# Bookkeeping of the third layer's group pipeline: tables and tokens shared by the interaction, squaring and projection steps

A Trainium2 kernel in raw Bass, reviewed for correctness before it was run.

## The reference

~~~python
import numpy as np
import jax
import jax.numpy as jnp
def _softmax(x, axis=-1):
    return jax.nn.softmax(x, axis=axis)
def _gelu(x):
    return jax.nn.gelu(x, approximate=True)
def _silu(x):
    return jax.nn.silu(x)
def _sigmoid(x):
    return jax.nn.sigmoid(x)
def _layernorm(x, axis=-1, eps=1e-05):
    m = jnp.mean(x, axis=axis, keepdims=True)
    v = jnp.var(x, axis=axis, keepdims=True)
    return (x - m) / jnp.sqrt(v + eps)
def _scatter_add(tgt, idx, src, axis=0):
    return tgt.at[idx].add(src)
def _segment_sum(src, seg, n):
    return jax.ops.segment_sum(src, seg, n)
kernel_name = 'mk_gnn_resnorm_d4_gnn_r32_740c87'
def setup_inputs(seed: int=0):
    np.random.seed(seed)
    _w = jnp.asarray
    def _rec_inputs():
        import jax
        import jax.numpy as jnp
        _gk = jax.random.key(seed)
        x = -0.0002117 + 1 * jax.random.normal(jax.random.fold_in(_gk, 1), (3125, 256), jnp.float32)
        _s = jax.random.randint(jax.random.fold_in(_gk, 2), (25000,), 0, 3125, jnp.int32)
        _d = jax.random.randint(jax.random.fold_in(_gk, 3), (25000,), 0, 3125, jnp.int32)
        _loop = jnp.arange(3125, dtype=jnp.int32)
        src = jnp.concatenate([_s, _d, _loop])
        dst = jnp.concatenate([_d, _s, _loop])
        _o = jnp.argsort(dst, stable=True)
        src = src[_o]
        dst = dst[_o]
        edge_weight = jax.random.uniform(jax.random.fold_in(_gk, 13), (53125,), jnp.float32, 0.0, 1)
        return (x, src, dst, edge_weight)
    x, src, dst, edge_weight = _rec_inputs()
    def _L0_gnn_setup():
        import jax, jax.numpy as jnp
        import numpy as np
        N_NODES = 3125
        def sage_conv(x, edge_index, Wl, bl, Wr):
            src, dst = (edge_index[0], edge_index[1])
            msg = x[src]
            agg = jax.ops.segment_sum(msg, dst, num_segments=N_NODES)
            cnt = jax.ops.segment_sum(jnp.ones((edge_index.shape[1],), x.dtype), dst, num_segments=N_NODES)
            agg = agg / jnp.maximum(cnt, 1.0)[:, None]
            return agg @ Wl.T + bl + x @ Wr.T
        key = jax.random.key(seed)
        ks = jax.random.split(key, 8)
        d_in, d_hid, d_out, E = (256, 512, 256, 10000)
        s = lambda k, shape, fan: jax.random.normal(k, shape, jnp.float32) * (1.0 / np.sqrt(fan))
        return {'x': jax.random.normal(ks[0], (N_NODES, d_in), jnp.float32), 'edge_index': jax.random.randint(ks[1], (2, E), 0, N_NODES, dtype=jnp.int64), 'W1l': s(ks[2], (d_hid, d_in), d_in), 'b1l': jnp.zeros((d_hid,), jnp.float32), 'W1r': s(ks[3], (d_hid, d_in), d_in), 'W2l': s(ks[4], (d_out, d_hid), d_hid), 'b2l': jnp.zeros((d_out,), jnp.float32), 'W2r': s(ks[5], (d_out, d_hid), d_hid)}
    _L0_gnn_all = _L0_gnn_setup()
    _L0_gnn_in = {k: v for k, v in _L0_gnn_all.items() if k in ('W1l', 'b1l', 'W1r', 'W2l', 'b2l', 'W2r')}
    del _L0_gnn_all
    def _L1_gnn_setup():
        import jax, jax.numpy as jnp
        import numpy as np
        N_NODES = 3125
        NNZ = 100000
        DIM = 256
        HOPS = 3
        key = jax.random.key(seed)
        ks = jax.random.split(key, 8)
        m = jax.random.normal(ks[0], (N_NODES, DIM), dtype=jnp.float32)
        vals = jax.random.uniform(ks[1], (NNZ,), dtype=jnp.float32)
        scale = 1.0 / np.sqrt(DIM)
        Wn = jax.random.normal(ks[2], (HOPS, DIM, DIM), dtype=jnp.float32) * scale
        bn = jax.random.normal(ks[3], (HOPS, DIM), dtype=jnp.float32) * 0.01
        Ws = jax.random.normal(ks[4], (HOPS, DIM, DIM), dtype=jnp.float32) * scale
        bs = jax.random.normal(ks[5], (HOPS, DIM), dtype=jnp.float32) * 0.01
        rows = jax.random.randint(ks[6], (NNZ,), 0, N_NODES, dtype=jnp.int64)
        cols = jax.random.randint(ks[7], (NNZ,), 0, N_NODES, dtype=jnp.int64)
        return {'m': m, 'vals': vals, 'Wn': Wn, 'bn': bn, 'Ws': Ws, 'bs': bs, 'rows': rows, 'cols': cols}
    _L1_gnn_all = _L1_gnn_setup()
    _L1_gnn_in = {k: v for k, v in _L1_gnn_all.items() if k in ('Wn', 'bn', 'Ws', 'bs')}
    del _L1_gnn_all
    def _L2_gnn_setup():
        import jax, jax.numpy as jnp
        import numpy as np
        N_NODES = 25000
        N_EDGES = 12500
        D = 256
        key = jax.random.key(seed)
        k1, k2, k3, k4, k5 = jax.random.split(key, 5)
        feat = jax.random.normal(k1, (N_NODES, D), dtype=jnp.float32)
        src = jax.random.randint(k2, (N_EDGES,), 0, N_NODES, dtype=jnp.int32)
        dst = jax.random.randint(k3, (N_EDGES,), 0, N_NODES, dtype=jnp.int32)
        a = float(np.sqrt(6.0 / (D + D)))
        W1 = jax.random.uniform(k4, (D, D), minval=-a, maxval=a, dtype=jnp.float32)
        W2 = jax.random.uniform(k5, (D, D), minval=-a, maxval=a, dtype=jnp.float32)
        b = jnp.zeros((D,), dtype=jnp.float32)
        return {'feat': feat, 'W1': W1, 'W2': W2, 'b': b, 'src': src, 'dst': dst}
    _L2_gnn_all = _L2_gnn_setup()
    _L2_gnn_in = {k: v for k, v in _L2_gnn_all.items() if k in ('W1', 'W2', 'b')}
    del _L2_gnn_all
    def _L3_gnn_setup():
        import jax, jax.numpy as jnp
        import numpy as np
        N, E = (50000, 25000)
        IN_DIM, HEADS, OUT_DIM = (256, 8, 32)
        NEG_SLOPE = 0.2
        LN_EPS = 1e-05
        key = jax.random.key(seed)
        ks = jax.random.split(key, 8)
        HC = HEADS * OUT_DIM
        x = jax.random.normal(ks[0], (N, IN_DIM), dtype=jnp.float32)
        edge_index = jax.random.randint(ks[1], (2, E), 0, N, dtype=jnp.int32)
        W = jax.random.normal(ks[2], (IN_DIM, HC), dtype=jnp.float32) / np.sqrt(IN_DIM)
        att_src = jax.random.normal(ks[3], (HEADS, OUT_DIM), dtype=jnp.float32) / np.sqrt(OUT_DIM)
        att_dst = jax.random.normal(ks[4], (HEADS, OUT_DIM), dtype=jnp.float32) / np.sqrt(OUT_DIM)
        bias = jnp.zeros((HC,), dtype=jnp.float32)
        ln_gamma = jnp.ones((HC,), dtype=jnp.float32)
        ln_beta = jnp.zeros((HC,), dtype=jnp.float32)
        return {'x': x, 'edge_index': edge_index, 'W': W, 'att_src': att_src, 'att_dst': att_dst, 'bias': bias, 'ln_gamma': ln_gamma, 'ln_beta': ln_beta}
    _L3_gnn_all = _L3_gnn_setup()
    _L3_gnn_in = {k: v for k, v in _L3_gnn_all.items() if k in ('W', 'att_src', 'att_dst', 'bias', 'ln_gamma', 'ln_beta')}
    del _L3_gnn_all
    return {'x': x, 'src': src, 'dst': dst, 'edge_weight': edge_weight, 'L0_gnn_W1l': _L0_gnn_in['W1l'], 'L0_gnn_b1l': _L0_gnn_in['b1l'], 'L0_gnn_W1r': _L0_gnn_in['W1r'], 'L0_gnn_W2l': _L0_gnn_in['W2l'], 'L0_gnn_b2l': _L0_gnn_in['b2l'], 'L0_gnn_W2r': _L0_gnn_in['W2r'], 'L1_gnn_Wn': _L1_gnn_in['Wn'], 'L1_gnn_bn': _L1_gnn_in['bn'], 'L1_gnn_Ws': _L1_gnn_in['Ws'], 'L1_gnn_bs': _L1_gnn_in['bs'], 'L2_gnn_W1': _L2_gnn_in['W1'], 'L2_gnn_W2': _L2_gnn_in['W2'], 'L2_gnn_b': _L2_gnn_in['b'], 'L3_gnn_W': _L3_gnn_in['W'], 'L3_gnn_att_src': _L3_gnn_in['att_src'], 'L3_gnn_att_dst': _L3_gnn_in['att_dst'], 'L3_gnn_bias': _L3_gnn_in['bias'], 'L3_gnn_ln_gamma': _L3_gnn_in['ln_gamma'], 'L3_gnn_ln_beta': _L3_gnn_in['ln_beta']}
def reference(x, src, dst, edge_weight, L0_gnn_W1l, L0_gnn_b1l, L0_gnn_W1r, L0_gnn_W2l, L0_gnn_b2l, L0_gnn_W2r, L1_gnn_Wn, L1_gnn_bn, L1_gnn_Ws, L1_gnn_bs, L2_gnn_W1, L2_gnn_W2, L2_gnn_b, L3_gnn_W, L3_gnn_att_src, L3_gnn_att_dst, L3_gnn_bias, L3_gnn_ln_gamma, L3_gnn_ln_beta):
    import jax
    import jax.numpy as jnp
    def _L0_gnn_ref(x, edge_index, W1l, b1l, W1r, W2l, b2l, W2r):
        import jax, jax.numpy as jnp
        import numpy as np
        N_NODES = 3125
        def sage_conv(x, edge_index, Wl, bl, Wr):
            src, dst = (edge_index[0], edge_index[1])
            msg = x[src]
            agg = jax.ops.segment_sum(msg, dst, num_segments=N_NODES)
            cnt = jax.ops.segment_sum(jnp.ones((edge_index.shape[1],), x.dtype), dst, num_segments=N_NODES)
            agg = agg / jnp.maximum(cnt, 1.0)[:, None]
            return agg @ Wl.T + bl + x @ Wr.T
        h = sage_conv(x, edge_index, W1l, b1l, W1r)
        h = jax.nn.relu(h)
        out = sage_conv(h, edge_index, W2l, b2l, W2r)
        return out
    def _L1_gnn_ref(m, vals, Wn, bn, Ws, bs, rows, cols):
        import jax, jax.numpy as jnp
        import numpy as np
        N_NODES = 3125
        NNZ = 100000
        DIM = 256
        HOPS = 3
        N = m.shape[0]
        hop_num = Wn.shape[0]
        H = m
        for i in range(hop_num):
            msg = H[cols] * vals[:, None]
            Hn = jax.ops.segment_sum(msg, rows, num_segments=N)
            Hn = Hn @ Wn[i].T + bn[i]
            Hs = H @ Ws[i].T + bs[i]
            H = Hn + Hs
            if i != hop_num - 1:
                H = jax.nn.elu(H)
        return H
    def _L2_gnn_ref(feat, W1, W2, b, src, dst):
        import jax, jax.numpy as jnp
        import numpy as np
        N_NODES = 25000
        N_EDGES = 12500
        D = 256
        n = feat.shape[0]
        ones = jnp.ones(src.shape[0], dtype=feat.dtype)
        out_deg = jnp.maximum(jax.ops.segment_sum(ones, src, num_segments=n), 1.0)
        in_cnt = jax.ops.segment_sum(ones, dst, num_segments=n)
        t1 = feat @ W1
        msg = t1[src] + feat[src] * feat[dst] @ W2
        scale = jnp.sqrt(out_deg[src]) * jnp.sqrt(out_deg[dst])
        msg = msg / scale[:, None]
        agg = jax.ops.segment_sum(msg, dst, num_segments=n)
        embed = jnp.where(in_cnt[:, None] > 0, t1 + agg, jnp.zeros_like(t1))
        embed = embed + b
        embed = jax.nn.leaky_relu(embed, negative_slope=0.01)
        norm = jnp.linalg.norm(embed, axis=1, keepdims=True)
        embed = embed / jnp.maximum(norm, 1e-12)
        return embed
    def _L3_gnn_ref(x, edge_index, W, att_src, att_dst, bias, ln_gamma, ln_beta):
        import jax, jax.numpy as jnp
        import numpy as np
        N, E = (50000, 25000)
        IN_DIM, HEADS, OUT_DIM = (256, 8, 32)
        NEG_SLOPE = 0.2
        LN_EPS = 1e-05
        n = x.shape[0]
        loop = jnp.arange(n, dtype=edge_index.dtype)
        src = jnp.concatenate([edge_index[0], loop])
        dst = jnp.concatenate([edge_index[1], loop])
        h = (x @ W).reshape(n, HEADS, OUT_DIM)
        a_src = jnp.einsum('nhc,hc->nh', h, att_src)
        a_dst = jnp.einsum('nhc,hc->nh', h, att_dst)
        e = jax.nn.leaky_relu(a_src[src] + a_dst[dst], NEG_SLOPE)
        m = jax.ops.segment_max(e, dst, num_segments=n)
        e = jnp.exp(e - m[dst])
        denom = jax.ops.segment_sum(e, dst, num_segments=n)
        alpha = e / (denom[dst] + 1e-16)
        out = jax.ops.segment_sum(h[src] * alpha[:, :, None], dst, num_segments=n)
        out = out.reshape(n, HEADS * OUT_DIM) + bias
        mu = jnp.mean(out, axis=-1, keepdims=True)
        var = jnp.mean(jnp.square(out - mu), axis=-1, keepdims=True)
        return ln_gamma * (out - mu) * jax.lax.rsqrt(var + LN_EPS) + ln_beta
    edge_index = jnp.stack([src, dst])
    x = _layernorm(x + _L0_gnn_ref(x, edge_index, L0_gnn_W1l, L0_gnn_b1l, L0_gnn_W1r, L0_gnn_W2l, L0_gnn_b2l, L0_gnn_W2r), axis=-1)
    x = _layernorm(x + _L1_gnn_ref(x, edge_weight, L1_gnn_Wn, L1_gnn_bn, L1_gnn_Ws, L1_gnn_bs, src, dst), axis=-1)
    x = _layernorm(x + _L2_gnn_ref(x, L2_gnn_W1, L2_gnn_W2, L2_gnn_b, src, dst), axis=-1)
    x = _layernorm(x + _L3_gnn_ref(x, edge_index, L3_gnn_W, L3_gnn_att_src, L3_gnn_att_dst, L3_gnn_bias, L3_gnn_ln_gamma, L3_gnn_ln_beta), axis=-1)
    return x
_drawn_inputs = setup_inputs
def setup_inputs(seed=0):
    import zlib
    import numpy as np
    out = dict(_drawn_inputs(seed))
    spreads = {'L0_gnn_b1l': (0.0, 0.1),
     'L0_gnn_b2l': (0.0, 0.1),
     'L2_gnn_b': (0.0, 2.0),
     'L3_gnn_bias': (0.0, 0.1),
     'L3_gnn_ln_gamma': (1.0, 0.2),
     'L3_gnn_ln_beta': (0.0, 0.1)}
    factors = {'L0_gnn_W1l': 2.672,
     'L1_gnn_bn': 41.855,
     'L1_gnn_bs': 30.834,
     'L3_gnn_att_src': 64.0,
     'L3_gnn_att_dst': 64.0}
    for name, (base, spread) in spreads.items():
        noise = np.random.default_rng([zlib.crc32(name.encode()), seed]).standard_normal(out[name].shape)
        drawn = base * np.exp(spread * noise) if base else spread * noise
        out[name] = jnp.asarray(drawn.astype(out[name].dtype))
    for name, factor in factors.items():
        out[name] = (out[name] * factor).astype(out[name].dtype)
    return out
~~~

## The kernel before

This version passed the check below.

Parts that the change does not touch are left out, as marked.

~~~python
from contextlib import ExitStack
import numpy as np
import concourse.bass as bass
from concourse import mybir
F32 = mybir.dt.float32
BF16 = mybir.dt.bfloat16
I32 = mybir.dt.int32
ALU = mybir.AluOpType
ACT = mybir.ActivationFunctionType
AX_X = mybir.AxisListType.X
P = 128
NODES = 3125
EDGES = 53125
DIM = 256
HIDDEN = 512
HOPS = 3
HEADS = 8
HEAD_DIM = DIM // HEADS
HEAD_ROW = HEAD_DIM + 1
ATT_ROW = HEADS * HEAD_ROW
NODE_TILES = -(-NODES // P)
TILES_AT_ONCE = 4
PADDED_NODES = NODE_TILES * P
LAST_ROWS = NODES - (NODE_TILES - 1) * P
WINDOWED_NODES = PADDED_NODES + P
EDGE_TILES = 416
PADDED_EDGES = EDGE_TILES * P
UNROLL = 8
RING_TURNS = 4
GROUP = 4
GROUPS = UNROLL // GROUP
TURNS = EDGE_TILES // UNROLL
GATHERED_TURNS = 22
CONTROL = UNROLL + GROUPS
SCAN_ROWS = P // HEADS
SCAN_TILES = EDGE_TILES // SCAN_ROWS
SCAN_LEN = SCAN_TILES * P
PAD_NODE = PADDED_NODES - 1
RECORD = 4
BIG = 1.0e30
LN_EPS = 1e-5
K_IN = DIM // P
K_HID = HIDDEN // P
class Program:
    ENGINES = ("pe", "dve", "act", "pool", "sp")
    def __init__(self, nc, stack):
        self.nc, self.stack = nc, stack
        self.queue = {e: [] for e in self.ENGINES}
        self.done = {e: stack.enter_context(nc.semaphore(f"done_{e}")) for e in self.ENGINES}
        self.count = {}
    def sem(self, name):
        return self.stack.enter_context(self.nc.semaphore(name))
    def op(self, e, fn, *waits, sem=None, by=1):
        sem = self.done[e] if sem is None else sem
        self.count[sem.name] = self.count.get(sem.name, 0) + by
        waits = [w for w in waits if w is not None]
        def emit(eng):
# ... lines 58 to 64 left out
    def last(self, e):
        return self.done[e], self.count.get(self.done[e].name, 0)
    def run(self, block):
        names = dict(pe=block.tensor, dve=block.vector, act=block.scalar, pool=block.gpsimd, sp=block.sync)
# ... lines 69 to 73 left out
def residual_gnn(nc, a, out):
    with ExitStack() as stack:
        pr = Program(nc, stack)
        def sb(name, shape, dt=F32):
            return stack.enter_context(nc.sbuf_tensor(name, shape, dt))
# ... lines 79 to 124 left out
        rdeg = sb("inverse_root_degree", [P, NODE_TILES])
        sq = sb("squares", [P, NODE_TILES])
        late, at = w_c[:, :, :, :, :].rearrange("p a b c d -> p (a b c d)"), [0]
        def part_of_late(n, pattern, **dims):
# ... lines 129 to 150 left out
        psum = [stack.enter_context(nc.psum_tensor(f"bank{i}", [P, 512], F32)) for i in range(8)]
        def dram(name, r, c):
            return nc.dram_tensor(name, (r, c), F32, kind="Internal").ap()
# ... lines 154 to 159 left out
        t_sort = nc.dram_tensor("table_edges_by_src", (PADDED_EDGES, RECORD), I32, kind="Internal").ap()
# ... lines 161 to 178 left out
        def bank():
# ... lines 180 to 182 left out
            i = turn[0] % 8
            return i, psum[i], reader.get(i)
        V = lambda fn, *w: pr.op("dve", fn, *w)
        A = lambda fn, *w: pr.op("act", fn, *w)
        T = lambda fn, *w: pr.op("pe", fn, *w)
# ... lines 188 to 254 left out
        TURN_BANK, OWN_BANK = 4, 5
        def edge_pass(table, ready, edges, width=DIM, planes=K_IN, count_in=False, count_out=False, after=None,
# ... lines 257 to 370 left out
            if count_out:
                T(lambda e: e.matmul(psum[7][:, 0:NODE_TILES], zeros_b[:, :], zeros_b[:, 0:NODE_TILES], start=True,
                                     stop=False, skip_group_check=True), c_zb, reader.get(7))
            def pe_turn(e, i, regs, ahead, here):
                e.load(regs, control[0:1, bass.ds(i * CONTROL + UNROLL, GROUPS)])
# ... lines 376 to 462 left out
        def sort_steps(started, records_ok):
            read, row_read, made = {}, {}, {}
            carry = first_place
            def count(g):
# ... lines 467 to 470 left out
                landed = pr.dma("act", s_src_row[b], row,
                                a["src_run"][0:1, 1 + g * UNROLL * P:1 + (g + 1) * UNROLL * P].broadcast_to([P, UNROLL * P]),
                                row_read.get(g - 2), (s_mm, UNROLL + passes[0] * EDGE_TILES))
                t = V(lambda e: e.tensor_tensor(
                    src_lo_hot[:, :, :], iota[:, :].unsqueeze(1).broadcast_to([P, UNROLL, P]),
                    src_lo[:, cols].unsqueeze(2).broadcast_to([P, UNROLL, P]), ALU.is_equal), started, made.get("counted"))
                hot = V(lambda e: e.tensor_tensor(
                    hi_hot[b][:, :, 0:NODE_TILES], iota[:, 0:NODE_TILES].unsqueeze(1).broadcast_to([P, UNROLL, NODE_TILES]),
# ... lines 479 to 482 left out
                for k in range(UNROLL):
                    t = written[k % 3] = V(lambda e, k=k: e.scalar_tensor_tensor(
                        out=unread[k % 3], in0=row[:, k * P:(k + 1) * P], scalar=src_f[:, g * UNROLL + k:g * UNROLL + k + 1],
                        in1=earlier, op0=ALU.is_equal, op1=ALU.mult,
                        accum_out=ranks[:, b * UNROLL + k:b * UNROLL + k + 1]), written[k % 3])
                row_read[g] = t
                blocks = psum[7][:, 0:(UNROLL + 1) * NODE_TILES].rearrange("p (k n) -> p k n", n=NODE_TILES)
                c = carry
                T(lambda e: e.matmul(blocks, ident[:, :], c.unsqueeze(1).broadcast_to([P, UNROLL + 1, NODE_TILES]),
                                     start=True, stop=False, skip_group_check=True), started, made.get("snap"), reader.get(7))
                for k in range(UNROLL):
                    m = T(lambda e, k=k: e.matmul(
# ... lines 495 to 497 left out
                made["counted"] = m
                made["snap"] = A(lambda e: e.copy(before_tile[b], psum[7][:, 0:(UNROLL + 1) * NODE_TILES]), m, read.get(g - 2))
                reader[7] = made["snap"]
                made[g] = made["snap"]
                carry = before_tile[b][:, UNROLL * NODE_TILES:(UNROLL + 1) * NODE_TILES]
            def look_up(g):
                b = g % 2
                lo_ok = V(lambda e: e.tensor_scalar(lo_T.rearrange("p k n -> p (k n)"), src_row_lo[b], part[:, 0:1], None,
                                                    ALU.is_equal), row_read[g], read.get(g - 1))
                i, ps, freed = bank()
                for k in range(UNROLL):
# ... lines 509 to 572 left out
        NODE_CHUNK = 512
# ... lines 574 to 627 left out
        for c, (n0, n1) in enumerate(chunks):
# ... lines 629 to 642 left out
            for jj in range(wdt // P):
# ... lines 644 to 650 left out
                sort_beside(2)
                cp = A(lambda e, ps=ps, j=j: e.copy(stage[:, j % 4, 0:DIM], ps[:, 0:DIM]), m, staged.get(j % 4))
                reader[i] = V(lambda e, ps=ps, j=j: e.tensor_tensor(own[:, j, 0:DIM], own[:, j, 0:DIM], ps[:, DIM:2 * DIM],
                                                                    ALU.add), m, xb, cp)
# ... lines 655 to 679 left out
        x_flat = x[:, :, :].rearrange("p t d -> p (t d)")
        s_row_tile = pr.sem("row_tile_copied")
        halves = src_lo_hot[:, :, :].rearrange("p k n -> p (k n)").bitcast(F32)
        row_tile, turned_tile = halves[:, 0:DIM], halves[:, DIM:2 * DIM].rearrange("p (k n) -> p k n", k=K_IN)
        for e, sem in (("act", s_xt), ("dve", s_own), ("pe", s_turned), ("pe", s_own_made)):
            pr.queue[e].append(lambda g, sem=sem: g.sem_inc(sem, 1))
        class OwnProduct:
            count = [0]
            def __init__(self, rows_of, stride, ready, weights, bias=None, keep=False):
                self.rows_of, self.stride, self.weights, self.bias, self.keep = rows_of, stride, weights, bias, keep
                self.done = self.count[0] * NODE_TILES
                self.count[0] += 1
                banks_read = [reader[b] for b in (TURN_BANK, OWN_BANK) if b in reader]
                pr.queue["pe"].append(lambda e: [e.wait_ge(*w) for w in banks_read])
                pr.queue["act"].append(lambda e: e.wait_ge(*ready))
                pr.queue["act"].append(self.act)
                self.transposed = reader[TURN_BANK] = s_xt, self.done + NODE_TILES + 1
                self.stored = reader[OWN_BANK] = s_own, self.done + NODE_TILES + 1
            def act(self, e):
                with e.Fori(0, NODE_TILES) as i:
                    e.wait_ge(s_turned, i + (self.done + 1))
                    e.copy(row_tile, self.rows_of[:, bass.ds(i * self.stride, DIM)]).then_inc(s_row_tile, 1)
                    e.wait_ge(s_turned, i + (self.done + 2))
                    e.wait_ge(s_own_made, i + (self.done + 1))
                    turned = psum[TURN_BANK][:, 0:DIM].rearrange("p (k n) -> p k n", k=K_IN)
                    if self.keep:
                        e.copy(xT[:, :, bass.ds(i * P, P)], turned)
                    e.copy(turned_tile, turned).then_inc(s_xt, 1)
            def transpose(self, e, i):
                e.wait_ge(s_row_tile, i + (self.done + 1))
                e.wait_ge(s_xt, i + (self.done + 1))
                for k in range(K_IN):
                    m = e.transpose(psum[TURN_BANK][:, k * P:(k + 1) * P], row_tile[:, k * P:(k + 1) * P], ident[:, :])
                m.then_inc(s_turned, 1)
            def multiply(self, e, i):
                e.wait_ge(s_xt, i + (self.done + 2))
                e.wait_ge(s_own, i + (self.done + 1))
                for k in range(K_IN):
                    m = e.matmul(psum[OWN_BANK][:, 0:DIM], turned_tile[:, k, :], self.weights[:, k, :],
                                 start=(k == 0), stop=(k == K_IN - 1))
                m.then_inc(s_own_made, 1)
            def dve(self, e, i):
                e.wait_ge(s_own_made, i + (self.done + 2))
                o = own_flat[:, bass.ds(i * ATT_ROW, DIM)]
                if self.bias is None:
                    e.tensor_copy(o, psum[OWN_BANK][:, 0:DIM]).then_inc(s_own, 1)
                else:
                    e.tensor_tensor(o, psum[OWN_BANK][:, 0:DIM], brow[:, self.bias, :], ALU.add).then_inc(s_own, 1)
        table = written[0]
        own_rows = x_flat, DIM, x_normed
        w2 = w_a[:, 0:2 * K_IN * DIM].rearrange("p (s k n) -> p s k n", s=2, k=K_IN)
        w3_row = DIM + 2 * HEADS
        w3 = w_a[:, 2 * K_IN * DIM:2 * K_IN * DIM + K_IN * w3_row].rearrange("p (k n) -> p k n", k=K_IN)
        free = pr.last("pe")
        s_w2 = pr.sem("late_weights_loaded")
        pr.dma("sp", s_w2, w2[:, 0, :, :], a["l2w1"].rearrange("(k p) n -> p k n", p=P), free)
        pr.dma("sp", s_w2, w2[:, 1, :, :], a["l2w2"].rearrange("(k p) n -> p k n", p=P))
        l_w2 = pr.dma("sp", s_w2, w3[:, :, 0:DIM], a["l3w"].rearrange("(k p) n -> p k n", p=P))
        t = V(lambda e: e.tensor_scalar(part_i[:, :], part_i[:, :], 5, None, ALU.arith_shift_right), pr.last("dve"))
        t = V(lambda e: e.tensor_copy(head_of[:, 0:1], part_i[:, :]), t)
        for k in range(1, K_IN):
            t = V(lambda e, k=k: e.tensor_scalar(head_of[:, k:k + 1], head_of[:, 0:1], float(k * P // HEAD_DIM), None, ALU.add), t)
        for k in range(K_IN):
            for r in range(2):
                t = V(lambda e, k=k, r=r: e.tensor_scalar(att_heads[:, k, r * HEADS:(r + 1) * HEADS], iota[:, 0:HEADS],
                                                          head_of[:, k:k + 1], att[:, r, k:k + 1], ALU.is_equal, ALU.mult), t, l_w)
        for k in range(K_IN):
            i, ps, freed = bank()
            for c in range(K_IN):
                m = T(lambda e, ps=ps, k=k, c=c: e.transpose(ps[:, c * P:(c + 1) * P], w3[:, k, c * P:(c + 1) * P], ident[:, :]),
                      freed, l_w2)
            turned = V(lambda e, ps=ps: e.tensor_copy(tmp[:, 0, 0:DIM], ps[:, 0:DIM]), m, t)
            reader[i] = turned
            i, ps, freed = bank()
            for c in range(K_IN):
                m = T(lambda e, ps=ps, c=c: e.matmul(ps[:, 0:2 * HEADS], tmp[:, 0, c * P:(c + 1) * P], att_heads[:, c, :],
                                                     start=(c == 0), stop=(c == K_IN - 1)), freed, turned, *staged.values())
            reader[i] = t = V(lambda e, ps=ps, k=k: e.tensor_copy(w3[:, k, DIM:], ps[:, 0:2 * HEADS]), m, l_w2)
        by_src = finish_sort()
        s_wc = pr.sem("hop_weights_loaded")
        for s, n in enumerate(("wn", "ws")):
            for h in range(HOPS):
                l_wc = pr.dma("sp", s_wc, w_c[:, h, s, :, :], a[n][h].rearrange("(k p) n -> p k n", p=P), by_src_ok[0])
        pr.queue["pe"].append(lambda e: e.wait_ge(*l_wc))
        for hop in range(HOPS):
            pass_done = edge_pass(t_x[hop], table, by_src,
                                  beside=OwnProduct(*own_rows, w_c[:, hop, 1, :, :], B_HOP + hop))
            def neighbours(j, hop=hop):
                i, ps, freed = bank()
                for k in range(K_IN):
                    m = T(lambda e, ps=ps, j=j, k=k, hop=hop: e.matmul(ps[:, 0:DIM], agg[:, k, j * P:(j + 1) * P],
                                                              w_c[:, hop, 0, k, :], start=(k == 0), stop=(k == K_IN - 1)),
                          freed, pass_done)
                return i, ps, m
            if hop < HOPS - 1:
                exponential = {}
                def negative_part(g):
                    for j in g:
                        i, ps, m = neighbours(j)
                        reader[i] = t = V(lambda e, ps=ps, j=j: e.tensor_tensor(own[:, j, 0:DIM], ps[:, 0:DIM],
                                                                                own[:, j, 0:DIM], ALU.add), m)
                    t = V(lambda e: e.tensor_scalar(tiles(spare, g), tiles(own, g)[:, :, 0:DIM], 0.0, None, ALU.min), t)
                    exponential[g] = A(lambda e: e.activation(tiles(spare, g), tiles(spare, g), ACT.Exp), t)
                def elu(g):
                    h = tiles(own, g)[:, :, 0:DIM]
                    t = V(lambda e: e.tensor_scalar(h, h, 0.0, None, ALU.max), pr.last("dve"))
                    t = V(lambda e: e.scalar_tensor_tensor(out=h, in0=tiles(spare, g), scalar=-1.0, in1=h,
                                                           op0=ALU.add, op1=ALU.add), exponential[g], t)
                    written[0] = write_rows(t_x[hop + 1], own[:, :, 0:DIM], g, t)
                in_groups(negative_part, elu)
                table = written[0]
                own_rows = own_flat, ATT_ROW, pr.last("dve")
                pr.queue["dve"].append(lambda e, table=table: e.wait_ge(*table))
        def y1(g):
            for j in g:
                i, ps, m = neighbours(j)
                reader[i] = t = V(lambda e, ps=ps, j=j: e.tensor_tensor(own[:, j, 0:DIM], ps[:, 0:DIM],
                                                                        own[:, j, 0:DIM], ALU.add), m)
            t = V(lambda e: e.tensor_tensor(tiles(x, g), tiles(x, g), tiles(own, g)[:, :, 0:DIM], ALU.add), t)
            roots[g] = mean_and_root(lambda j: x[:, j, :], g, t)
        def norm1(g):
            for j, t in zip(g, normalize(g, roots[g])):
                t = A(lambda e, j=j: e.activation(spare[:, j, :], x[:, j, :], ACT.Copy, scale=rdeg[:, j:j + 1]), t)
            written[0] = write_rows(t_g, spare, g, t)
        in_groups(y1, norm1)
        pr.queue["pe"].append(lambda e: e.wait_ge(*l_w2))
        table = written[0]
        product = OwnProduct(x_flat, DIM, table, w2[:, 0, :, :], keep=True)
        own_ready = product.stored
        pass_done = edge_pass(t_g, table, by_dst, beside=product)
        cuts = [(lo, min(lo + TILES_AT_ONCE * P, PADDED_NODES)) for lo in range(0, PADDED_NODES, TILES_AT_ONCE * P)]
        prod = [V(lambda e, lo=lo, hi=hi: e.tensor_tensor(xT[:, :, lo:hi], xT[:, :, lo:hi], agg[:, 0:K_IN, lo:hi], ALU.mult),
                  pass_done, product.transposed) for lo, hi in cuts]
        heads = lambda ap: ap.rearrange("p (h c) -> p h c", h=HEADS)
        h_rows = own[:, :, :].rearrange("p t (h c) -> p t h c", h=HEADS)
        squared, turned_ok, projected = {}, {}, [None] * 3
        def interact(g):
            o = tiles(own, g)[:, :, 0:DIM]
            for j in g:
                i, ps, freed = bank()
                pairs = [(agg, 0, k) for k in range(K_IN)] + [(xT, 1, k) for k in range(K_IN)]
                for q, (l, s, k) in enumerate(pairs):
                    m = T(lambda e, ps=ps, j=j, l=l, s=s, k=k, q=q: e.matmul(
                        ps[:, 0:DIM], l[:, k, j * P:(j + 1) * P], w2[:, s, k, :], start=(q == 0), stop=(q == 3)),
                        freed, prod[j // TILES_AT_ONCE])
                reader[i] = t = V(lambda e, ps=ps, j=j: e.scalar_tensor_tensor(
                    out=own[:, j, 0:DIM], in0=ps[:, 0:DIM], scalar=rdeg[:, j:j + 1], in1=own[:, j, 0:DIM],
                    op0=ALU.mult, op1=ALU.add), m, own_ready)
            last_product[g] = m
            for j in g:
                t = V(lambda e, j=j: e.scalar_tensor_tensor(
                    out=own[:, j, 0:DIM], in0=own[:, j, 0:DIM], scalar=mask[:, j:j + 1], in1=brow[:, B_L2, :],
                    op0=ALU.mult, op1=ALU.add), t)
            t = V(lambda e: e.scalar_tensor_tensor(out=o, in0=o, scalar=0.01, in1=o, op0=ALU.mult, op1=ALU.max), t)
            bent[g] = t
        def square(g):
            t = bent[g]
            for j in g:
                sqd = A(lambda e, j=j: e.activation(tmp[:, j % 4, 0:DIM], own[:, j, 0:DIM], ACT.Square,
                                                    accum_out=sq[:, j:j + 1]), t, squared.get(j - 4))
                squared[j] = sqd
            lengths[g] = sqd
        def length_and_norm(g):
            q = tiles(sq, g)
            t = V(lambda e: e.tensor_scalar(q, q, 1e-24, None, ALU.max), lengths[g])
            t = A(lambda e: e.activation(q, q, ACT.Sqrt), t)
            t = V(lambda e: e.reciprocal(q, q), t)
            for j in g:
                t2 = V(lambda e, j=j: e.scalar_tensor_tensor(out=x[:, j, :], in0=own[:, j, 0:DIM], scalar=sq[:, j:j + 1],
                                                             in1=x[:, j, :], op0=ALU.mult, op1=ALU.add), t)
            roots[g] = mean_and_root(lambda j: x[:, j, :], g, t2)
        def normalize_and_ones(g):
            ones_ok = V(lambda e: e.memset(tiles(h_rows, g)[:, :, :, HEAD_DIM:HEAD_ROW], 1.0), pr.last("dve"))
            normed[g] = ones_ok, normalize(g, roots[g])
        def project(g):
            ones_ok, rows_ok = normed[g]
            for j, row_ok in zip(g, rows_ok):
                i, ps, freed = bank()
                for k in range(K_IN):
                    m = T(lambda e, ps=ps, j=j, k=k: e.transpose(ps[:, k * P:(k + 1) * P], x[:, j, k * P:(k + 1) * P], ident[:, :]),
                          freed if k == 0 else None, row_ok if k == 0 else None)
                reader[i] = turned = A(lambda e, ps=ps, j=j: e.copy(
                    xT[:, :, j * P:(j + 1) * P], ps[:, 0:DIM].rearrange("p (k n) -> p k n", k=K_IN)), m, last_product[g])
                turned_ok[j] = turned
            for j in g:
                i, ps, freed = bank()
                for k in range(K_IN):
                    m = T(lambda e, ps=ps, j=j, k=k: e.matmul(ps[:, 0:DIM + 2 * HEADS], xT[:, k, j * P:(j + 1) * P],
                                                              w3[:, k, :], start=(k == 0), stop=(k == K_IN - 1)),
                          freed, turned_ok[j])
                A(lambda e, ps=ps, j=j: e.copy(h_rows[:, j, :, 0:HEAD_DIM], heads(ps[:, 0:DIM])), m, ones_ok)
                reader[i] = cp = A(lambda e, ps=ps, j=j: e.copy(
                    a_both[:, :, j, :], ps[:, DIM:DIM + 2 * HEADS].rearrange("p (r h) -> p r h", h=HEADS)))
            projected[0] = m
            write_rows(t_as, a_src, g, cp)
            projected[1] = write_rows(t_h, own, g, cp)
            projected[2] = cp
        last_product, bent, lengths, normed = {}, {}, {}, {}
        in_order((2, normalize_and_ones), (1, length_and_norm), (0, interact), (2, project), (0, square))
        last_projection, w_h, a_ok = projected
        p_all = hidden[:, 0:EDGE_TILES * HEADS]
        s_gas = pr.sem("edge_a_src_landed")
        def gather_a_src(e):
            e.wait_ge(*w_h)
            for t in range(GATHERED_TURNS * UNROLL):
                e.indirect_dma_start(out=p_all[:, t * HEADS:(t + 1) * HEADS], out_offset=None, in_=t_as,
                                     in_offset=bass.IndirectOffsetOnAxis(ap=src[:, t:t + 1], axis=0)).then_inc(s_gas, 16)
        pr.queue["pool"].append(gather_a_src)
        g_as = (s_gas, 16 * GATHERED_TURNS * UNROLL)
        runs, seg, prev = agg[:, 0, :], agg[:, 1, :], agg[:, 2, :]
        seg_i, prev_i = seg.bitcast(I32), prev.bitcast(I32)
        s_seg = pr.sem("scan_dst_loaded")
        free = pr.last("pe")
        for r in range(SCAN_ROWS):
            pr.dma("act", s_seg, seg_i[r * HEADS:(r + 1) * HEADS, :],
                   a["dst_run"][0:1, 1 + r * SCAN_LEN:1 + (r + 1) * SCAN_LEN].broadcast_to([HEADS, SCAN_LEN]), free, pr.last("dve"))
            l_seg = pr.dma("act", s_seg, prev_i[r * HEADS:(r + 1) * HEADS, :],
                           a["dst_run"][0:1, r * SCAN_LEN:(r + 1) * SCAN_LEN].broadcast_to([HEADS, SCAN_LEN]))
        t = V(lambda e: e.tensor_tensor(seg, seg_i, prev_i, ALU.not_equal), l_seg)
        seg_ok = V(lambda e: e.tensor_scalar(seg, seg, -BIG, None, ALU.mult), t)
        def expand_a_src():
            table = a_src.rearrange("p t h -> p (t h)")
            mem = xT[:, :, :].rearrange("p k n -> p (k n)")
            n = UNROLL * P
            row = [mem[:, b * n:(b + 1) * n].bitcast(I32) for b in range(2)]
            low = mem[:, 2 * n:3 * n].bitcast(I32)
            low_hot = [mem[:, (3 + b) * n:(4 + b) * n] for b in range(2)]
            high_hot = [hidden[:, EDGE_TILES * HEADS + b * UNROLL * NODE_TILES:
                               EDGE_TILES * HEADS + (b + 1) * UNROLL * NODE_TILES]
                        .rearrange("p (k n) -> p k n", n=NODE_TILES) for b in range(2)]
            chosen = agg[:, 0, 0:UNROLL * NODE_TILES * HEADS]
            by_tile = lambda ap: ap.rearrange("p (k n h) -> p k n h", n=NODE_TILES, h=HEADS)
            row_read, bank_read, multiplied, summed = {}, {}, {}, {}
            two = 2 * NODE_TILES * HEADS
            def choose(g):
                b = g % 2
                for q in range(UNROLL // 2):
                    t = V(lambda e, q=q: e.tensor_tensor(
                        by_tile(chosen[:, q * two:(q + 1) * two]), by_tile(psum[4 * b + q][:, 0:two]),
                        high_hot[b][:, 2 * q:2 * q + 2, :].unsqueeze(3).broadcast_to([P, 2, NODE_TILES, HEADS]),
                        ALU.mult), multiplied[g], summed.get(g - 1))
                    reader[4 * b + q] = t
                bank_read[g] = t
                summed[g] = V(lambda e: e.tensor_reduce(
                    p_all[:, g * UNROLL * HEADS:(g + 1) * UNROLL * HEADS].rearrange("p (k h) -> p k h", h=HEADS),
                    by_tile(chosen).rearrange("p k n h -> p k h n"), AX_X, ALU.add), t)
                return summed[g]
            low_read = None
            for g in range(GATHERED_TURNS, TURNS):
                b = g % 2
                landed = pr.dma("sp", s_src_row[b], row[b],
                                a["src_run"][0:1, 1 + g * n:1 + (g + 1) * n].broadcast_to([P, n]),
                                row_read.get(g - 2), last_projection)
                t = V(lambda e, b=b: e.tensor_scalar(low, row[b], P - 1, None, ALU.bitwise_and), landed, low_read)
                row_read[g] = t
                low_read = V(lambda e, b=b: e.tensor_scalar(low_hot[b], low, part[:, 0:1], None, ALU.is_equal), t, multiplied.get(g - 2))
                hot = V(lambda e, b=b, g=g: e.tensor_tensor(
                    high_hot[b], iota[:, 0:NODE_TILES].unsqueeze(1).broadcast_to([P, UNROLL, NODE_TILES]),
                    src_hi_of[:, g * UNROLL:(g + 1) * UNROLL].unsqueeze(2).broadcast_to([P, UNROLL, NODE_TILES]),
                    ALU.is_equal), src_hi_ready, bank_read.get(g - 2))
                for k in range(UNROLL):
                    m = T(lambda e, b=b, k=k: e.matmul(
                        psum[4 * b + k // 2][:, (k % 2) * (two // 2):(k % 2 + 1) * (two // 2)],
                        low_hot[b][:, k * P:(k + 1) * P], table, start=True, stop=True),
                        hot, a_ok, bank_read.get(g - 2), reader.get(4 * b + k // 2))
                multiplied[g] = m
                if g > GATHERED_TURNS:
                    choose(g - 1)
            return choose(TURNS - 1), m
        high = src_lo[:, :].bitcast(I32)
        src_hi_of = src_hi[:, :]
        t = V(lambda e: e.tensor_scalar(high, src[:, :], 7, None, ALU.arith_shift_right))
        src_hi_ready = V(lambda e: e.tensor_copy(src_hi_of, high), t)
        expanded, xt_free = expand_a_src()
        by_step = V(lambda e: e.tensor_copy(prev.rearrange("p (k r h) -> p k r h", r=SCAN_ROWS, k=SCAN_TILES),
                                            p_all.rearrange("p (r k h) -> p k r h", r=SCAN_ROWS, k=SCAN_TILES)), seg_ok, g_as, expanded)
        for k in range(SCAN_TILES):
            i, ps, freed = bank()
            m = T(lambda e, ps=ps, k=k: e.transpose(ps[:, 0:P], prev[:, k * P:(k + 1) * P], ident[:, :]), freed, by_step)
            got = V(lambda e, ps=ps, k=k: e.tensor_copy(runs[:, k * P:(k + 1) * P], ps[:, 0:P]), m)
            reader[i] = got
        run1 = V(lambda e: e.tensor_tensor_scan(prev, seg, runs, -BIG, ALU.add, ALU.max), got)
        low = V(lambda e: e.tensor_reduce(small[:, 0, 0:1], seg, AX_X, ALU.min))
        i, ps, freed = bank()
        T(lambda e, ps=ps: e.transpose(ps[0:1, 0:P], prev[:, SCAN_LEN - 1:SCAN_LEN], ident[:, :]), freed, run1)
        m = T(lambda e, ps=ps: e.transpose(ps[0:1, P:2 * P], small[:, 0, 0:1], ident[:, :]), low)
        c = V(lambda e, ps=ps: e.tensor_copy(small[0:1, 1, :], ps[0:1, 0:P]), m)
        c = V(lambda e, ps=ps: e.tensor_copy(small[0:1, 2, :], ps[0:1, P:2 * P]))
        reader[i] = c
        c = V(lambda e: e.memset(small[0:1, 3, 0:HEADS], -BIG), c)
        for h in range(HEADS):
            by_run = lambda q, lo, n, h=h: small[0:1, q, :].rearrange("p (r h) -> p r h", h=HEADS)[:, lo:lo + n, h]
            c = V(lambda e, f=by_run: e.tensor_tensor_scan(f(3, 1, SCAN_ROWS - 1), f(2, 0, SCAN_ROWS - 1), f(1, 0, SCAN_ROWS - 1),
                                                           -BIG, ALU.add, ALU.max), c)
        i, ps, freed = bank()
        m = T(lambda e, ps=ps: e.matmul(ps[:, 0:1], small[0:1, 3, :], ones[0:1, 0:1], start=True, stop=True), freed, c)
        c = V(lambda e, ps=ps: e.tensor_copy(small[:, 0, 1:2], ps[:, 0:1]), m)
        reader[i] = c
        run2 = V(lambda e: e.tensor_tensor_scan(prev, seg, runs, small[:, 0, 1:2], ALU.add, ALU.max), c)
        back = runs[:, :].rearrange("p (r k h) -> p k r h", r=SCAN_ROWS, k=SCAN_TILES)
        for k in range(SCAN_TILES):
            i, ps, freed = bank()
            m = T(lambda e, ps=ps, k=k: e.transpose(ps[:, 0:P], prev[:, k * P:(k + 1) * P], ident[:, :]), freed, run2)
            got = V(lambda e, ps=ps, k=k: e.tensor_copy(back[:, k, :, :], ps[:, 0:P].rearrange("p (r h) -> p r h", h=HEADS)), m)
            reader[i] = got
        w_run = pr.dma("sp", s_tab, t_run.rearrange("(p t) h -> p (t h)", p=P), runs, got)
        pos, pos_hi = small[:, 0, 0:NODE_TILES], small[:, 1, 0:NODE_TILES]
        pos_i, hi_i = small[:, 2, 0:NODE_TILES].bitcast(I32), small[:, 3, 0:NODE_TILES].bitcast(I32)
        t = V(lambda e: e.tensor_scalar(pos, ends[:, :], 1.0, 0.0, ALU.subtract, ALU.max), got)
        t = V(lambda e: e.tensor_copy(pos_i, pos), t)
        t = V(lambda e: e.tensor_scalar(hi_i, pos_i, 7, None, ALU.arith_shift_right), t)
        t = V(lambda e: e.tensor_copy(pos_hi, hi_i), t)
        t = V(lambda e: e.scalar_tensor_tensor(out=pos, in0=pos_hi, scalar=-float(P), in1=pos, op0=ALU.mult, op1=ALU.add), t)
        t = V(lambda e: e.scalar_tensor_tensor(out=pos, in0=pos, scalar=float(EDGE_TILES), in1=pos_hi, op0=ALU.mult, op1=ALU.add), t)
        last_row = V(lambda e: e.tensor_copy(pos_i, pos), t)
        mx = tmp[:, 0, 0:NODE_TILES * HEADS]
        mx3 = mx.rearrange("p (t h) -> p t h", h=HEADS)
        s_last = pr.sem("segment_max_landed")
        def gather_last(e):
            e.wait_ge(*w_run)
            e.wait_ge(*last_row)
            for j in range(NODE_TILES):
                e.indirect_dma_start(out=mx[:, j * HEADS:(j + 1) * HEADS], out_offset=None, in_=t_run,
                                     in_offset=bass.IndirectOffsetOnAxis(ap=pos_i[:, j:j + 1], axis=0)).then_inc(s_last, 16)
        g_last = (s_last, 16 * NODE_TILES)
        V(lambda e: e.tensor_tensor(x[:, :, :], x[:, :, :], brow[:, B_BETA:B_BETA + 1, :].broadcast_to([P, NODE_TILES, DIM]),
                                    ALU.add), last_projection)
        nh = [P, NODE_TILES, HEADS]
        ad3, m3 = am[:, 0:NODE_TILES, 0:HEADS], am[:, 0:NODE_TILES, HEADS:2 * HEADS]
        z3 = tmp[:, 1, 0:NODE_TILES * HEADS].rearrange("p (t h) -> p t h", h=HEADS)
        t = V(lambda e: e.memset(am[:, :, :], 0.0))
        t = V(lambda e: e.tensor_copy(ad3, a_dst[:, :, :]), t)
        t = V(lambda e: e.tensor_tensor(mx3, mx3, mask[:, :].unsqueeze(2).broadcast_to(nh), ALU.mult), g_last, t)
# ... lines 1013 to 1125 left out
        def inner_norm(g):
            r = V(lambda e: e.reciprocal(tiles(rstd, g), tiles(rstd, g)), roots[g])
            shift = V(lambda e: e.scalar_tensor_tensor(out=tiles(sq, g), in0=tiles(mv, g)[:, :, 0], scalar=-1.0,
                                                       in1=tiles(rstd, g), op0=ALU.mult, op1=ALU.mult), r)
            for j in g:
                t = A(lambda e, j=j: e.activation(spare[:, j, :], spare[:, j, :], ACT.Identity, bias=sq[:, j:j + 1],
                                                  scale=rstd[:, j:j + 1]), shift)
            y = tiles(spare, g)
# ... lines 1134 to 1138 left out
        def store(g):
            r = V(lambda e: e.reciprocal(tiles(rstd, g), tiles(rstd, g)), roots[g])
            shift = V(lambda e: e.scalar_tensor_tensor(out=tiles(sq, g), in0=tiles(mv, g)[:, :, 0], scalar=-1.0,
                                                       in1=tiles(rstd, g), op0=ALU.mult, op1=ALU.mult), r)
            for j in g:
                t = A(lambda e, j=j: e.activation(x[:, j, :], x[:, j, :], ACT.Identity, bias=sq[:, j:j + 1],
                                                  scale=rstd[:, j:j + 1]), shift)
            full = [j for j in g if tile_rows(j) == P]
# ... lines 1147 to 1159 left out
def all_staged(pr, staged):
    toks = list(staged.values())
    done = pr.done["sp"]
    pr.count[done.name] = pr.count.get(done.name, 0) + 1
    def emit(eng):
        for s, v in toks:
# ... lines 1166 to 1169 left out
def kernel(**inputs):
# ... lines 1171 to 1204 left out
    aps = {n: nc.dram_tensor(n, v.shape, mybir.dt.from_np(v.dtype), kind="ExternalInput").ap()
           for n, v in data.items()}
    out = nc.dram_tensor("out", (NODES, DIM), F32, kind="ExternalOutput").ap()
# ... lines 1208 to 1211 left out
~~~

## The change

The edit tidies how the third layer's pipelined steps hand their completion tokens to one another. The dictionary holding the token of the leaky-relu result gets the name `activated`. `square` looks the token up where each activation waits on it, without going through a local. The tables `squared`, `turned_ok` and `projected` are set up on two lines. The instruction stream is meant to stay as it was.

~~~diff
--- before.py
+++ after.py
@@ -811,9 +811,10 @@
         prod = [V(lambda e, lo=lo, hi=hi: e.tensor_tensor(xT[:, :, lo:hi], xT[:, :, lo:hi], agg[:, 0:K_IN, lo:hi], ALU.mult),
                   pass_done, product.transposed) for lo, hi in cuts]
         heads = lambda ap: ap.rearrange("p (h c) -> p h c", h=HEADS)
         h_rows = own[:, :, :].rearrange("p t (h c) -> p t h c", h=HEADS)
-        squared, turned_ok, projected = {}, {}, [None] * 3
+        squared, turned_ok = {}, {}
+        projected = [None] * 3
         def interact(g):
             o = tiles(own, g)[:, :, 0:DIM]
             for j in g:
                 i, ps, freed = bank()
@@ -830,14 +831,13 @@
                 t = V(lambda e, j=j: e.scalar_tensor_tensor(
                     out=own[:, j, 0:DIM], in0=own[:, j, 0:DIM], scalar=mask[:, j:j + 1], in1=brow[:, B_L2, :],
                     op0=ALU.mult, op1=ALU.add), t)
             t = V(lambda e: e.scalar_tensor_tensor(out=o, in0=o, scalar=0.01, in1=o, op0=ALU.mult, op1=ALU.max), t)
-            bent[g] = t
+            activated[g] = t
         def square(g):
-            t = bent[g]
             for j in g:
                 sqd = A(lambda e, j=j: e.activation(tmp[:, j % 4, 0:DIM], own[:, j, 0:DIM], ACT.Square,
-                                                    accum_out=sq[:, j:j + 1]), t, squared.get(j - 4))
+                                                    accum_out=sq[:, j:j + 1]), activated[g], squared.get(j - 4))
                 squared[j] = sqd
             lengths[g] = sqd
         def length_and_norm(g):
             q = tiles(sq, g)
@@ -873,9 +873,9 @@
             projected[0] = m
             write_rows(t_as, a_src, g, cp)
             projected[1] = write_rows(t_h, own, g, cp)
             projected[2] = cp
-        last_product, bent, lengths, normed = {}, {}, {}, {}
+        last_product, activated, lengths, normed = {}, {}, {}, {}
         in_order((2, normalize_and_ones), (1, length_and_norm), (0, interact), (2, project), (0, square))
         last_projection, w_h, a_ok = projected
         p_all = hidden[:, 0:EDGE_TILES * HEADS]
         s_gas = pr.sem("edge_a_src_landed")
~~~

## The check

The check is the build for the chip, then a run in the instruction-level simulator with its race detector on. The run must end, and the outputs must be finite and agree with the reference within bounds. The ways it can end:

A. it passes
B. a data race: two accesses to the same memory (SBUF, PSUM or DRAM) that nothing orders, a PSUM bank conflict among them
C. a semaphore race: a wait that different increments can meet, or an increment or clear that is not ordered with a wait and can change what the wait sees
D. deadlock or hang: instructions wait on each other for ever, whether the build finds the cycle, the simulator stops, or the run times out
E. NaN or inf turns up in an output or on the way
F. wrong values: finite, but they differ from the reference by more than the check allows
G. a read of memory that was never written or still holds another tile's data, or an access out of bounds
H. the build refuses the kernel: no space, an operand or instruction that the hardware rules do not allow, or a check of the builder such as low-precision accumulation
I. the chip stops the program with an error

## The review, before the run

**What the edit can alter.** Four places change: the initialisation of `squared`, `turned_ok` and `projected`; the key store at the end of `interact`; the wait argument in `square`; and the name bound on the line before `in_order`. No operand, shape, bank choice or engine assignment is touched. The questions are whether any wait token differs, and whether a Python name now resolves differently.

**The wait in `square`.** Before, `t = bent[g]` was read once and passed to every ACT operation of the group. The loop assigns `sqd`, never `t`, so `t` held the same token on every trip. Now `activated[g]` is an argument of `A(...)`, evaluated when `pr.op` is called and not inside the deferred lambda. Nothing rewrites `activated[g]` between `interact(g)` and `square(g)`, so all four tiles of a full group get the identical `(semaphore, value)` pair.

**Order of store and lookup.** The list `in_order((2, normalize_and_ones), (1, length_and_norm), (0, interact), (2, project), (0, square))` is unchanged. `interact` and `square` share lag 0, and `interact` stands first. The old dictionary had the same lookup order, so no KeyError is new. `activated` is bound on the line before `in_order` runs, so the closures find it. `lengths[g]` and `last_product[g]` already use `g` as a key.

**Initialisation.** `squared, turned_ok = {}, {}` and `projected = [None] * 3` give the same two dictionaries and three-element list. `last_projection, w_h, a_ok = projected` still unpacks three values filled by the last `project`. The other line builds four separate dictionaries for four names.

**Data behind the token.**
- `own`: the last DVE leaky-relu of the group writes `o`, and its token is what ACT waits on before reading `own[:, j, 0:DIM]`. Safe.
- `tmp[:, j % 4, 0:DIM]`: four slots, 25 tiles. Tile j reuses the slot of j-4 and waits on `squared.get(j - 4)`. Unchanged.
- `sq`: each ACT operation writes column j through `accum_out`. `length_and_norm` waits on `lengths[g]`, the last ACT operation of the group, and the in-order ACT queue makes that cover the earlier columns. Unchanged.
- `own` overwritten later: the ones memset is on DVE after `length_and_norm` has waited for the squares, and the ACT copies in `project` wait on `ones_ok`. Unchanged.
- `xT`: copies in `project` wait on `last_product[g]`, still set in `interact`.

**Counts.** `square` issues 25 ACT operations in total, as before, each adding one to `done_act`. `interact` issues the same DVE operations. Every later absolute semaphore value is therefore the same, including the values `pr.last` returns.

**PSUM and numerics.** `bank()` is called in the same sequence, so the rotation and the `reader` entries match the earlier version. The Square, the 1e-24 floor, the Sqrt and the reciprocal are untouched. No new read of unwritten memory is possible with the same instructions.

**Least trusted place.** The new name is local to all of `residual_gnn`, parts of which are not shown. A later use of `bent` would now fail with a NameError. An earlier `activated` read inside a deferred lambda would see the new dictionary. In the visible code `bent` occurs only at three of the edited places and `activated` nowhere else. Most tokens in this kernel are passed as eager arguments, and for a read already evaluated that way a later reuse of the name at trace time would be harmless. A small chance remains for the hidden lines.

A 96%, B 1%, C 0.5%, D 0.5%, E 0.3%, F 0.7%, G 0.3%, H 0.6%, I 0.1%.

Forecast: A.

## The result

The version passed the check.

## Which parts matter

Each of these was run through the same check:

- the change without its part at lines 815 to 815 (from `squared, turned_ok, projected = {}, {}, [None] * 3`) of the kernel before: passed the check

## Why

The edit renames one dictionary, moves one lookup into the call that uses it, and splits one assignment. By the printed code no wait token changes, so the instructions and their waits stay those of the version that had passed. The check passed.

**The wait of `square` on the leaky-relu.** ACT reads `own[:, j, 0:DIM]`, which DVE last wrote in `interact` through `out=o`. The token stored there is now `activated[g] = t`, taken after that write.

`activated[g]` stands as a positional argument of `A(...)`, outside `lambda e, j=j:`. Python evaluates it when the operation is recorded. The old local `t` was set once before the loop and never reassigned in it, because the loop binds `sqd`. The loop does not rewrite `activated[g]` either, so both forms pass the same token for every tile of the group.

Had the argument been dropped, only `squared.get(j - 4)` would remain. That is an ACT token, or None for the first four tiles. ACT's read of `own` would then have lost its direct wait on DVE's leaky-relu. Not run.

**The name and the order of steps.** `activated` is bound by `last_product, activated, lengths, normed = {}, {}, {}, {}`, one line above the `in_order` call. The closures look the name up when `in_order` calls them.

`(0, interact)` stands before `(0, square)` in that call, as it did before the change, so the store still precedes the lookup as it did under the old name. A rename that reached only one of the three places would have left a name unbound and stopped the build. Not run.

**Separate tables.** That line makes four distinct dictionaries, all keyed by `g`. If one dictionary had been bound to all four names, `last_product[g]` in `project` could have returned the pair that `normalize_and_ones` stores in `normed[g]`, instead of a PE token. Not run.

**The split initialisation.** `squared, turned_ok = {}, {}` and `projected = [None] * 3` make two fresh dictionaries and a three-element list, as the single line did. `project` fills the list by index and `last_projection, w_h, a_ok = projected` unpacks it.

Here a run decides: the change with the old one-line form kept at this place also passed. The split is not needed for the pass.

**Reuse of `tmp` and `sq`.** Tile `j` writes slot `j % 4` and waits on `squared.get(j - 4)`, the earlier user of that slot. `lengths[g] = sqd` still names the group's last square, and `length_and_norm` waits on it before DVE touches that group's columns of `sq`. Neither line's meaning changed.

**Counts.** No `pr.op` call was added, removed or moved. The counters behind `pr.last` advance as before, so the absolute semaphore values used later are the same.

**What the evidence leaves open.** The rename and the inlined lookup were not run apart from each other. That the built program is identical rests on reading the printed code; no comparison of the two built programs is shown. The pass itself shows that no omitted line that runs needed the old name.

## On a chip

No chip run of either version is shown. By the code the edit issues the same instructions with the same waits, so it adds no question of its own. The `ACT.Sqrt` in `length_and_norm` was there before, and the Trainium skill's "ScalarE: Activation LUTs" advises measuring square-root error where precision matters, because its table is built to a loose budget; that rests on the skill page.

## The review in hindsight

The forecast of A was right. The deciding step was the paragraph on the wait in `square`. It noted that `t` was never reassigned in the loop, and that `activated[g]` is "evaluated when `pr.op` is called and not inside the deferred lambda". Together these make the tokens identical for every tile of a group.

The check that `activated` is bound just above `in_order`, and that `interact` precedes `square` there, closed the KeyError suspicion. The claim that the split initialisation is neutral was borne out by the run that kept the old line.

The remaining doubt was put on a possible use of the old name in lines left out. That was the sensible place for it, and the pass settled it. Two details, "all four tiles of a full group" and a total of 25 ACT operations, depend on the grouping helper, whose body is left out. The verdict did not rest on them, since the edit leaves the grouping alone.

## What to carry to other kernels

When an edit only renames or inlines a synchronisation token, check when the expression is evaluated: an argument of the recording call is fixed as the program is built, while a name inside a deferred lambda is read later. Check that the old local was never reassigned between its first read and its last use. Check that the new name is bound before the steps are called and that every visible store and lookup was renamed. Check too that no recorded operation is added, removed, moved or given another semaphore or increment, since later absolute semaphore values depend on all of these.
